# A change to a kernel

A Trainium2 kernel in raw Bass. Each change is traced through the code before it is run; then its result is given, and at the end why.

## The kernel

This version passes the check below. Parts that the changes do not touch are left out, as marked.

~~~python
from contextlib import ExitStack
import numpy as np
import concourse.bass as bass
from concourse import mybir
F32 = mybir.dt.float32
BF16 = mybir.dt.bfloat16
I32 = mybir.dt.int32
ALU = mybir.AluOpType
ACT = mybir.ActivationFunctionType
AX = mybir.AxisListType
P = 128
D = 256
HEADS, DH = 8, 32
# ... lines 14 to 16 left out
CUTS = 0.04, 0.12, 0.265, 0.30, 0.55
U = 16
REC = 8
PLACE = 7
AW = D + HEADS
XW = D + 2 * HEADS
# ... lines 23 to 37 left out
    def at(self, i, u, back=0):
        q, s = divmod(u - back, self.size)
        j = i + q
        if isinstance(j, int) and not 0 <= self.size * j + s < self.n:
            return None
        return j, s
    def count(self, t, back=0):
        c = self.size * t[0] + t[1] + 1 - back
        return None if isinstance(c, int) and c <= 0 else c
# ... lines 47 to 74 left out
def wait_count(eng, sem, count):
    if count is not None and not (isinstance(count, int) and count <= 0):
        eng.wait_ge(sem, count)
# ... lines 78 to 88 left out
        _, held = self.eng.bass.values_load_multi_w_load_instructions(
            self.values[0:1, bass.ds(first + self.ahead, n)], engines=[self.eng.engine], min_val=0, max_val=self.max_val,
            skip_runtime_bounds_check_because="the lists hold at most NB buckets' places, offsets up to EP - P and counts of tiles and pairs")
# ... lines 92 to 105 left out
        self.NB = -(-n_nodes // P)
# ... lines 107 to 116 left out
def constants(nc, c, ctx):
    sh = c.sh
    sb = lambda name, shape, dt: ctx.enter_context(nc.sbuf_tensor(name, shape, dt))
    c.iota = sb("iota", [P, P], F32)
    c.iota_bf = sb("iota_bf", [P, P], BF16)
    c.ident = sb("ident", [P, P], F32)
    c.ident_bf = sb("ident_bf", [P, P], BF16)
# ... lines 124 to 127 left out
    c.before, c.upto = sb("before", [P, P], F32), sb("upto", [P, P], F32)
# ... lines 129 to 132 left out
    with ExitStack() as st:
        sem = lambda name: nc.alloc_semaphore(name)
        made = sem("made")
        block = st.enter_context(nc.Block())
# ... lines 137 to 169 left out
        def _(dve):
            nc.vector.memset(c.x[:, sh.NB - 1, :], 0.0)
class Edges:
    def __init__(self, nc, c, kind, ctx):
        sh = c.sh
        sb = lambda name, shape, dt=F32: ctx.enter_context(nc.sbuf_tensor(f"{name}_{kind}", shape, dt))
        self.kind = kind
        self.rec = sb("rec", [P, sh.COLS, REC])
# ... lines 178 to 180 left out
def list_stage(nc, c, edges, other=None, first=0, end=0):
    sh = c.sh
    NB, ND, COLS, NT = sh.NB, sh.ND, sh.COLS, sh.NT
    kind = edges.kind
    by_dst = kind == "dst"
    rec, key, begins = edges.rec, edges.key, edges.begins
    nb = c.counts[kind]
    own = sh.E - (P - 1) * COLS
    with ExitStack() as st:
        sb = lambda name, shape, dt=F32: st.enter_context(nc.sbuf_tensor(f"{name}_{kind}", shape, dt))
        sem = lambda name: nc.alloc_semaphore(f"{name}_{kind}")
# ... lines 192 to 197 left out
        allone, incl, whole = sb("allone", [P, COLS]), sb("incl", [P, COLS]), sb("whole", [P, COLS])
# ... lines 199 to 211 left out
        block = st.enter_context(nc.Block())
# ... lines 213 to 223 left out
        def _(sp):
            sp.wait_ge(zeroed, 2)
            load(sp, *((dst_i, c.dst_in) if by_dst else (src_i, c.src_in)), 1, 0, key_in)
            if by_dst:
                load(sp, next_i, c.dst_in, 1, 1, rest_in)
            else:
                full = (sh.NB - 1) * P
                sp.dma_start(c.x[:, 0:sh.NB - 1, :],
                             c.x_in[0:full, :].rearrange("(i p) d -> p i d", p=P)).then_inc(x_in, 16)
                sp.dma_start(c.x[0:sh.LAST, sh.NB - 1, :], c.x_in[full:sh.N, :]).then_inc(x_in, 16)
                sp.wait_ge(x_in, 32)
            sp.wait_ge(key_in, 48)
            if by_dst:
                sp.wait_ge(recorded, 1)
                sp.dma_start(edges.to.rearrange("(p n) w -> p (n w)", p=P), rec[:, :, :].rearrange("p n w -> p (n w)")).then_inc(written, 16)
                sp.wait_ge(written, 16)
        @block.scalar
        def _(act):
            act.wait_ge(zeroed, 2)
            load(act, *((src_i, c.src_in) if by_dst else (dst_i, c.dst_in)), 1, 0, rest_in)
            load(act, third, c.attr_in if by_dst else c.type_in, 3 if by_dst else 1, 0, rest_in)
            act.wait_ge(rest_in, 48 * (3 if by_dst else 2))
        @block.gpsimd
        def _(pool):
            nc.gpsimd.iota((src_i if by_dst else dst_i)[:, :], pattern=[[1, COLS]], base=0, channel_multiplier=0)
            nc.gpsimd.memset(third[:, :], 0.0 if by_dst else 0).then_inc(zeroed, 1)
            if by_dst:
                nc.gpsimd.iota(tile_no[:, :], pattern=[[1, NT]], base=0, channel_multiplier=0,
                               allow_small_or_imprecise_dtypes=True)
            nc.gpsimd.memset(begins[:, :], 0.0).then_inc(begun, 1)
            scatter.run(pool)
# ... lines 255 to 352 left out
def place_stage(nc, c, edges):
    sh = c.sh
    NB, COLS = sh.NB, sh.COLS
    kind = edges.kind
    with ExitStack() as st:
        sb = lambda name, shape, dt=F32: st.enter_context(nc.sbuf_tensor(f"{name}_{kind}", shape, dt))
        sem = lambda name: nc.alloc_semaphore(f"{name}_{kind}")
        pos, same = sb("pos", [P, COLS]), sb("own", [P, 4, COLS], BF16)
        psG = [st.enter_context(nc.psum_tensor(f"psG{k}_{kind}", [P, 1024], F32)) for k in range(4)]
        masked, ranked, raised, padded = sem("masked_here"), sem("ranked_here"), sem("raised"), sem("padded_here")
        block = st.enter_context(nc.Block())
        col_halves = ((0, 512), (512, COLS)) if COLS > 512 else ((0, COLS),)
        @block.gpsimd
        def _(pool):
            nc.gpsimd.iota(pos[:, :], pattern=[[1, COLS]], base=int(AWAY), channel_multiplier=COLS,
                           allow_small_or_imprecise_dtypes=True).then_inc(padded, 1)
            pool.wait_ge(padded, 1)
            nc.gpsimd.affine_select(out=pos[:, :], in_=pos[:, :], compare_op=ALU.is_ge, fill=0.0,
                                    base=-sh.E, pattern=[[1, COLS]], channel_multiplier=COLS).then_inc(padded, 1)
        @block.vector
        def _(dve):
            for d in range(NB + 2):
                if d < NB:
                    wait_count(dve, ranked, d - 3)
                    nc.vector.tensor_scalar(same[:, d % 4, :], edges.key[:, :], float(d), None, ALU.is_equal).then_inc(masked, 1)
                if d == 2:
                    dve.wait_ge(padded, 2)
                if d >= 2:
                    dve.wait_ge(ranked, d - 1)
                    wait_count(dve, raised, d - 2)
                    nc.vector.tensor_tensor(pos[:, :], pos[:, :], psG[(d - 2) % 4][:, 0:COLS], ALU.max).then_inc(raised, 1)
            dve.wait_ge(raised, NB)
            nc.vector.tensor_scalar(edges.rec[:, :, PLACE:PLACE + 1].bitcast(I32).rearrange("p n a -> p (n a)"), pos[:, :],
                                    -AWAY, None, ALU.add)
        @block.tensor
        def _(pe):
            for d in range(NB):
                wait_count(pe, raised, d - 3)
                ps = psG[d % 4]
                for a, z in col_halves:
                    nc.tensor.matmul(ps[:, a:z], c.digit_of[0:64 + NB, d:d + 1].to_broadcast([64 + NB, P]),
                                     edges.begins[0:64 + NB, a:z], start=True, stop=False, skip_group_check=True)
                pe.wait_ge(masked, d + 1)
                for a, z in col_halves:
                    last = nc.tensor.matmul(ps[:, a:z], c.rank_of[:, :], same[:, d % 4, a:z],
                                            start=False, stop=True, skip_group_check=True)
                last.then_inc(ranked, 1)
        @block.scalar
        def _(act):
            act.wait_ge(raised, NB)
        @block.sync
        def _(sp):
            sp.wait_ge(raised, NB)
# ... lines 406 to 432 left out
        def _(pool):
            scatter.run(pool)
def edge_pass(nc, c, kind, table, width, index_word, mode):
    sh = c.sh
    NT = sh.NT
# ... lines 438 to 443 left out
    with ExitStack() as st:
        sb = lambda name, shape, dt: st.enter_context(nc.sbuf_tensor(f"{name}_{nm}", shape, dt))
        pt = lambda name, shape=(P, 512): st.enter_context(nc.psum_tensor(f"{name}_{nm}", list(shape), F32))
        sem = lambda name: nc.alloc_semaphore(f"{name}_{nm}")
        rec = sb("recs", [P, U, REC], F32)
# ... lines 449 to 456 left out
        rec_in = [sem(f"rec_in{s}") for s in range(U)]
        row_in = [sem(f"row_in{s}") for s in range(U)]
        hots, sums, added, start = sem("hots"), sem("sums"), sem("added"), sem("start")
        cleared = sem("cleared")
        if mode == "attend":
# ... lines 462 to 464 left out
            turned, hotTs, nodes, ws, msgs, zchain = [sem(x) for x in ("turned", "hotTs", "nodes", "ws", "msgs", "zchain")]
            psF = [pt("psF0"), pt("psF1")]
# ... lines 467 to 480 left out
        def fours(t):
            return U // 4 * t[0] + t[1] // 4 + 1
        def fours_before(t, back):
            n = fours(t) - back
            return None if isinstance(n, int) and n <= 0 else n
# ... lines 486 to 490 left out
        block = st.enter_context(nc.Block())
# ... lines 492 to 528 left out
        def _(dve):
# ... lines 530 to 567 left out
            def one_hot(i, u):
# ... lines 569 to 572 left out
                iota = c.iota_bf if mode == "max" else c.iota
# ... lines 574 to 645 left out
        def _(act):
# ... lines 647 to 658 left out
            if mode == "attend":
                def step(i, u):
# ... lines 661 to 666 left out
                    if (t := ring.at(i, u, 2)) is not None:
                        act.wait_ge(turned, ring.count(t))
                        wait_count(act, nodes, ring.count(t, 4))
                        nc.scalar.copy(hotT[:, t[1] % 4, :], psF[t[1] % 2][:, 0:P]).then_inc(hotTs, 1)
                def beside(i, u):
                    if u == 4:
                        wait_count(act, joined, 2 * i)
                        nc.scalar.activation(h[:, 0, :], c.x[:, bass.ds(i, 1), :].rearrange("p a d -> p (a d)"), ACT.Relu,
                                             bias=c.nbias[:, bass.ds(i, 1)], scale=c.rstd[:, bass.ds(i, 1)]).then_inc(hs, 1)
# ... lines 676 to 687 left out
        def _(pe):
            def gather_sum(i, u, back, rows, ready):
# ... lines 690 to 692 left out
                for s_, n_ in ready(t):
                    pe.wait_ge(s_, n_)
                wait_count(pe, added, ring.count(t, banks))
                nc.tensor.matmul(psS[t[1] % banks][:, 0:cols], hot[:, t[1], :], rows(t), start=True, stop=True).then_inc(sums, 1)
            if mode == "attend":
                places = Places(nc.tensor, c.node_i, ring, NODE_LAG, sh.NB * 2 * HEADS)
                def step(i, u):
# ... lines 700 to 712 left out
                    if (t := ring.at(i, u)) is not None:
                        pe.wait_ge(hots, fours(t))
                        wait_count(pe, hotTs, ring.count(t, 2))
                        nc.tensor.transpose(psF[u % 2][:, 0:P], hot[:, u, :], c.ident[:, :]).then_inc(turned, 1)
# ... lines 717 to 732 left out
class PairTables:
    def __init__(self, nc, c, kind, st, shared):
        sb = lambda name, shape, dt=F32: st.enter_context(nc.sbuf_tensor(f"{name}_of_{kind}", shape, dt))
        sem = lambda name: nc.alloc_semaphore(f"{name}_of_{kind}")
        sh = c.sh
# ... lines 738 to 742 left out
        self.first, self.last = sb("first", [P, 1]), sb("last", [P, 1])
        self.cut, self.pairs, self.upto = sb("cut", [P, 1]), sb("pairs", [P, 1]), sb("upto", [P, 1])
        self.past, self.over, self.at, self.at_i = sb("past", [P, sh.NT]), sb("over", [P, sh.NT]), sb("at", [P, sh.NT]), sb("at_i", [P, sh.NT], I32)
        self.chain, self.begun, self.cuts, self.ended, self.listed, self.summed, self.told = [
            sem(x) for x in ("chain", "begun", "cuts", "ended", "listed", "summed", "told")]
    def dve(self, dve):
        nc, c, NB, NT = self.nc, self.c, self.c.sh.NB, self.c.sh.NT
# ... lines 750 to 756 left out
        def link(instruction):
            linked[0] += 1
            instruction.then_inc(self.chain, 1)
# ... lines 760 to 770 left out
        link(nc.vector.scalar_tensor_tensor(self.cut[0:NB, :], nb[0:NB, :], 0.0, self.low[0:NB, :], ALU.is_gt, ALU.mult))
        nc.vector.scalar_tensor_tensor(self.pairs[0:NB, :], self.last[0:NB, :], self.first[0:NB, 0:1], self.cut[0:NB, :],
                                       ALU.subtract, ALU.add).then_inc(self.cuts, 1)
# ... lines 774 to 779 left out
        for k, (a, z) in enumerate(self.halves):
            bucket, cuts, ends = self.ps[k][:, 0:z - a], self.ps[2 + k][:, 0:z - a], self.ps[4 + k][:, 0:z - a]
            nc.vector.tensor_scalar(base_f[:, a:z], bucket, float(P), None, ALU.mult)
            nc.vector.tensor_scalar(table[0:1, ahead + a:ahead + z], bucket[0:1, :], float(XW), None, ALU.mult)
            nc.vector.scalar_tensor_tensor(done[:, a:z], ends[0:1, :], 1.0, self.tile_no[0:1, a:z], ALU.add, ALU.add)
            link(nc.vector.tensor_tensor(self.at[:, a:z], self.tile_no[:, a:z], cuts, ALU.subtract))
# ... lines 786 to 792 left out
    def tensor(self, pe, free):
        nc, c, NB = self.nc, self.c, self.c.sh.NB
# ... lines 795 to 799 left out
        nc.tensor.matmul(psX[0:NB, 8:9], c.upto[0:NB, 0:NB], self.pairs[0:NB, 0:1], start=True, stop=True).then_inc(self.ended, 1)
        pe.wait_ge(self.listed, 1)
        for k, (a, z) in enumerate(self.halves):
            nc.tensor.matmul(self.ps[k][:, 0:z - a], c.ones[0:NB, :], self.past[0:NB, a:z], start=True, stop=True)
            nc.tensor.matmul(self.ps[2 + k][:, 0:z - a], self.cut[0:NB, 0:1].to_broadcast([NB, P]), self.past[0:NB, a:z],
                             start=True, stop=True)
            nc.tensor.matmul(self.ps[4 + k][:, 0:z - a], self.cut[0:NB, 0:1].to_broadcast([NB, P]), self.over[0:NB, a:z],
                             start=True, stop=True).then_inc(self.summed, 1)
def pair_stage(nc, c, edges, first, end):
    sh = c.sh
# ... lines 810 to 823 stand in the diff
            of_dst.tensor(pe, None)
            of_src.tensor(pe, of_dst)
        @block.vector
# ... lines 827 to 832 stand in the diff
    share = SHARE[mode]
    tiles, pairs, shared = Ring(sh.COLS, U), Ring(sh.NT, U), Ring(sh.NT // share, U // share)
    base_f, words, done = c.pair_base[kind], c.pair_table[kind], c.done[kind]
    rec_d = c.rec_dst if kind == "dst" else c.rec_src
    lag, got_lag = LAG[mode], GOT_LAG[mode]
    mlp = mode == "edge_mlp"
    nm = f"{mode}_{index_word}_{kind}"
    cols = D if mlp else D + 1
    with ExitStack() as st:
        sb = lambda name, shape, dt: st.enter_context(nc.sbuf_tensor(f"{name}_{nm}", shape, dt))
        pt = lambda name, shape=(P, 512): st.enter_context(nc.psum_tensor(f"{name}_{nm}", list(shape), F32))
        sem = lambda name: nc.alloc_semaphore(f"{name}_{nm}")
        tile_rec = sb("tile_rec", [P, U, REC], F32)
        rec = sb("recs", [P, U, REC], F32)
# ... lines 847 to 850 left out
        rec_in = [sem(f"rec_in{s}") for s in range(U)]
        row_in = [sem(f"row_in{s}") for s in range(U)]
        landed, rels, hots, sums, added, start, cleared = [
            sem(x) for x in ("landed", "rels", "hots", "sums", "added", "start", "cleared")]
# ... lines 855 to 868 stand in the diff
        banks = 3 if mlp else 4
        psS = [pt(f"psS{k}") for k in range(banks)]
        def bank_back(t):
            if banks == 4:
                return 4
            return {0: 1, 1: 4, 2: 4}.get(t[1], 3)
        def fours(t):
            return U // 4 * t[0] + t[1] // 4 + 1
        def fours_before(t, back):
            n = fours(t) - back
            return None if isinstance(n, int) and n <= 0 else n
# ... lines 880 to 894 stand in the diff
                if (t := tiles.at(i, u)) is not None:
                    if tiles.at(i, u, U) is not None:
# ... lines 897 to 900 left out
                    sp.dma_start(tile_rec[:, u, :], rec_d[bass.ds(P * (tiles.count(t) - 1), P), :]).then_inc(tile_in[u], 16)
                if (t := tiles.at(i, u, AHEAD)) is not None:
# ... lines 903 to 914 stand in the diff
                pool.wait_ge(start, 1)
            gate = Gate(pool, c.passed["pool"])
            def step(i, u):
                t = tiles.at(i, u)
                pool.wait_ge(tile_in[u], 16 * (t[0] + 1))
                gate.step()
                nc.gpsimd.indirect_dma_start(got[:, u, 0:width], None, table,
                                             bass.IndirectOffsetOnAxis(tile_rec[:, u, index_word:index_word + 1].bitcast(I32), 0)
                                             ).then_inc(row_in[u], 16)
# ... lines 924 to 940 stand in the diff
                needs = Places(nc.vector, (words[96:97, :], got_lag // share), shared, got_lag // share, sh.COLS, least=1)
            def add(i, u):
                if u == 0:
                    places.load(i)
# ... lines 945 to 951 stand in the diff
                here = c.acc[:, :, :].rearrange("p b w -> p (b w)")[:, bass.ds(places.of(u), cols)]
                nc.vector.tensor_tensor(here, here, psS[t[1] % banks][:, 0:cols], ALU.add).then_inc(added, 1)
            def begin(i, u):
                t = pairs.at(i, u)
                if t is None or u % 4:
                    return
                for s_ in range(u, u + 4):
                    dve.wait_ge(rec_in[s_], 16 * (t[0] + 1))
                nc.vector.tensor_tensor(rel[:, u // 4 % 2, :], rec[:, u:u + 4, 1], base_f[:, bass.ds(pairs.count(t) - 1, 4)],
                                        ALU.subtract).then_inc(rels, 1)
            def one_hot(i, u):
                t = pairs.at(i, u)
                if t is None or u % 4:
                    return
                dve.wait_ge(rels, fours(t))
                for k in range(4):
                    last = nc.vector.tensor_scalar(hot[:, u + k, :], c.iota[:, :], rel[:, u // 4 % 2, k:k + 1], None, ALU.is_equal)
                last.then_inc(hots, 1)
            def step(i, u):
                begin(i, u)
                if mlp:
                    if u == 0:
                        slots.load(i)
                        needs.load(i)
                    if (t := pairs.at(i, u, got_lag)) is not None:
                        if not t[1] % share:
                            dve.wait_ge(landed, needs.of(u // share))
                        dve.wait_ge(edged, fours(t))
# ... lines 980 to 982 stand in the diff
                                                psE[t[1] % 4][:, 0:D], ALU.add).then_inc(pres, 1)
                add(i, u)
                one_hot(i, u)
            pairs.run(dve, step, lag=lag)
        @block.scalar
        def _(act):
            head = Places(nc.scalar, (words[32:33, :], EARLY), Ring(sh.NT, EARLY), 0, sh.EP - P)
            offs = Places(nc.scalar, (words[32:33, :], EARLY), pairs, -EARLY, sh.EP - P)
            head.load(0)
            for u in range(EARLY):
                act.dma_start(rec[:, u, :], rec_d[bass.ds(head.of(u), P), :]).then_inc(rec_in[u], 16)
            def fetch(i, u):
                if u == 0:
                    offs.load(i)
                if (t := pairs.at(i, u, -EARLY)) is not None:
                    if (old := pairs.at(i, u, U - EARLY)) is not None:
                        act.wait_ge(hots, fours(old))
# ... lines 1000 to 1022 stand in the diff
                    nc.scalar.activation(msg[:, t[1] % 8, :], pre[:, t[1] % 4, :], ACT.Relu).then_inc(msgs, 1)
# ... lines 1024 to 1035 stand in the diff
                        slots.load(i)
                        needs.load(i)
                    if (t := pairs.at(i, u)) is not None:
                        pe.wait_ge(hots, fours(t))
                        if not u % share:
                            pe.wait_ge(landed, needs.of(u // share))
                        wait_count(pe, added, pairs.count(t, bank_back(t)))
# ... lines 1043 to 1058 stand in the diff
                    pe.wait_ge(msgs, pairs.count(t))
                    pe.wait_ge(hots, fours(t))
                    wait_count(pe, added, pairs.count(t, bank_back(t)))
                    nc.tensor.matmul(psS[t[1] % banks][:, 0:cols], hot[:, t[1], :], msg[:, t[1] % 8, :],
                                     start=True, stop=True).then_inc(sums, 1)
            pairs.run(pe, step, lag=8 if mlp else 0)
# ... lines 1065 to 1068 left out
        last = nc.vector.bn_stats(stats[:, u, :], c.x[:, bass.ds(G * i + u, 1), :].rearrange("p a d -> p (a d)"))
# ... lines 1070 to 1073 left out
        last = nc.vector.bn_aggr(moments[:, u, :], stats[:, u, :])
# ... lines 1075 to 1090 left out
def row(ap, n):
    return ap.rearrange("(a n) -> a n", a=1).to_broadcast([P, n])
def stats_stage(nc, c, edges, first, end):
    sh = c.sh
    ring = Ring(sh.NB, 7)
    nm = "stats"
    with ExitStack() as st:
        sb = lambda name, shape, dt=F32: st.enter_context(nc.sbuf_tensor(f"{name}_{nm}", shape, dt))
        stats, moments = sb("stats", [P, 7, 6]), sb("moments", [P, 7, 2])
        stated = nc.alloc_semaphore(f"stated_{nm}")
        roots = [nc.alloc_semaphore(f"{x}_{nm}") for x in ("begun", "rooted", "ended")]
        scatter = Scatter(nc, c, edges, first, end)
        block = st.enter_context(nc.Block())
        @block.gpsimd
        def _(pool):
            scatter.run(pool)
        @block.vector
        def _(dve):
            gate = Gate(dve, c.passed["dve"])
            def a_round(i):
                norm_steps(nc, c, dve, gate, ring, i, (stats, moments), stated)
            peeled(dve, ring.rounds, a_round)
            norm_ends(nc, c, dve, roots)
        @block.scalar
        def _(act):
            norm_roots(nc, c, act, roots)
def table_stage(nc, c, layer, edges, first, end):
    sh = c.sh
# ... lines 1119 to 1124 left out
    with ExitStack() as st:
        sb = lambda name, shape, dt=F32: st.enter_context(nc.sbuf_tensor(f"{name}_{nm}", shape, dt))
        pt = lambda name: st.enter_context(nc.psum_tensor(f"{name}_{nm}", [P, 512], F32))
        sem = lambda name: nc.alloc_semaphore(f"{name}_{nm}")
# ... lines 1129 to 1136 left out
        w_in, hs, turned, hTs, made, outs = [sem(x) for x in ("w_in", "hs", "turned", "hTs", "made", "outs")]
        left = [sem(f"left{s}") for s in range(SL)]
        scatter = Scatter(nc, c, edges, first, end)
        block = st.enter_context(nc.Block())
        @block.gpsimd
        def _(pool):
            scatter.run(pool)
# ... lines 1144 to 1146 left out
        def _(sp):
            if layer == 0:
                sp.dma_start(w[:, :, :], c.w1t_in[0:D, :].rearrange("(k p) n -> p k n", p=P)).then_inc(w_in, 16)
                sp.dma_start(bias[:, :], row(c.b1_in, D)).then_inc(w_in, 16)
            else:
                for r in range(NREL):
                    sp.dma_start(w[:, :, r * D:(r + 1) * D],
                                 c.wrel_in[r, :, :].rearrange("(k p) n -> p k n", p=P)).then_inc(w_in, 16)
            def step(i, u):
                t = ring.at(i, u)
                T = ring.count(t) - 1
# ... lines 1158 to 1177 left out
        def _(act):
            def step(i, u):
                if (t := ring.at(i, u)) is not None:
                    T = ring.count(t) - 1
                    wait_count(act, turned, ring.count(t, G))
                    nc.scalar.activation(h[:, u, :], c.x[:, bass.ds(T, 1), :].rearrange("p a d -> p (a d)"), ACT.Relu,
                                         bias=c.nbias[:, bass.ds(T, 1)], scale=c.rstd[:, bass.ds(T, 1)]).then_inc(hs, 1)
                if (t := ring.at(i, u, 2)) is not None:
                    act.wait_ge(turned, ring.count(t))
                    wait_count(act, made, ring.count(t, G - 2))
                    nc.scalar.copy(hT[:, t[1], :], psT[t[1] % 2][:, 0:D]).then_inc(hTs, 1)
            ring.run(act, step, lag=2)
        @block.vector
        def _(dve):
            def step(i, u):
                t = ring.at(i, u)
                wait_left(dve, t)
                if layer == 0:
                    dve.wait_ge(w_in, 32)
# ... lines 1197 to 1228 left out
def sage_update(nc, c, edges, first, end):
    sh = c.sh
    G = 7
    ring = Ring(sh.NB, G)
    with ExitStack() as st:
        sb = lambda name, shape, dt=F32: st.enter_context(nc.sbuf_tensor(f"{name}_sage", shape, dt))
        pt = lambda name: st.enter_context(nc.psum_tensor(f"{name}_sage", [P, 512], F32))
        sem = lambda name: nc.alloc_semaphore(f"{name}_sage")
# ... lines 1237 to 1244 left out
        w_in, hns, turned, turned_back, made, rs, sqs, step_, stated = [sem(x) for x in (
# ... lines 1246 to 1249 left out
        block = st.enter_context(nc.Block())
        @block.gpsimd
        def _(pool):
            scatter.run(pool)
        @block.sync
        def _(sp):
            sp.dma_start(w[:, :, :], c.w2t_in.rearrange("(k p) n -> p k n", p=P)).then_inc(w_in, 16)
            sp.wait_ge(w_in, 16)
        @block.scalar
        def _(act):
            def step(i, u):
                if (t := ring.at(i, u)) is not None:
                    T = ring.count(t) - 1
# ... lines 1263 to 1321 left out
def rgcn_update(nc, c):
    sh = c.sh
    G = 7
    ring = Ring(sh.NB, G)
    R = ring.rounds
    with ExitStack() as st:
        sb = lambda name, shape, dt=F32: st.enter_context(nc.sbuf_tensor(f"{name}_rgcn", shape, dt))
        pt = lambda name: st.enter_context(nc.psum_tensor(f"{name}_rgcn", [P, 512], F32))
        sem = lambda name: nc.alloc_semaphore(f"{name}_rgcn")
        flat = lambda ap: ap.rearrange("p a d -> p (a d)")
# ... lines 1332 to 1340 left out
        w_in, w_made, begun, rooted, scaled, normed = [sem(x) for x in ("w_in", "w_made", "begun", "rooted", "scaled", "normed")]
        hs, turned, hTs, made, outs, noted = [sem(x) for x in ("hs", "turned", "hTs", "made", "outs", "noted")]
        left = sem("left")
        block = st.enter_context(nc.Block())
        @block.sync
        def _(sp):
# ... lines 1347 to 1350 left out
            def send(i, u):
                t = ring.at(i, u)
                T = ring.count(t) - 1
# ... lines 1354 to 1362 left out
        def _(act):
# ... lines 1364 to 1368 left out
            def rows(i):
                act.wait_ge(normed, i + 1)
                for s in range(G + 4):
                    if s < G:
                        T = G * i + s
# ... lines 1374 to 1391 left out
        def _(dve):
# ... lines 1393 to 1402 left out
            def spreads(i):
# ... lines 1404 to 1463 left out
def range_stage(nc, c):
    sh = c.sh
    with ExitStack() as st:
        sb = lambda name, shape, dt=F32: st.enter_context(nc.sbuf_tensor(f"{name}_range", shape, dt))
        sem = lambda name: nc.alloc_semaphore(f"{name}_range")
# ... lines 1469 to 1472 left out
        block = st.enter_context(nc.Block())
        by_head = c.node[:, 0:sh.NB, 0:HEADS].rearrange("p b h -> p h b")
        @block.gpsimd
        def _(pool):
            pool.wait_ge(tops, 3)
            nc.gpsimd.partition_all_reduce(every[:, :], most[:, :], P, bass.bass_isa.ReduceOp.max).then_inc(alls, 1)
        @block.vector
        def _(dve):
            nc.vector.tensor_reduce(most[:, 0:HEADS], by_head, AX.X, ALU.max).then_inc(tops, 1)
            nc.vector.tensor_reduce(most[:, HEADS:2 * HEADS], by_head, AX.X, ALU.min).then_inc(tops, 1)
            dve.wait_ge(tops, 2)
            nc.vector.tensor_scalar(most[:, HEADS:2 * HEADS], most[:, HEADS:2 * HEADS], -1.0, None, ALU.mult).then_inc(tops, 1)
            dve.wait_ge(alls, 1)
            nc.vector.tensor_tensor(span[:, :], every[:, 0:HEADS], every[:, HEADS:2 * HEADS], ALU.add).then_inc(chain, 1)
            nc.vector.tensor_reduce(c.peak[:, :], every[:, 0:HEADS], AX.X, ALU.max)
            nc.vector.tensor_copy(c.top[:, :, 0:HEADS], every[:, 0:HEADS].unsqueeze(1).to_broadcast([P, sh.NB + 1, HEADS]))
            dve.wait_ge(chain, 1)
            nc.vector.tensor_reduce(widest[:, :], span[:, :], AX.X, ALU.max).then_inc(chain, 1)
            dve.wait_ge(chain, 2)
            nc.vector.tensor_scalar(c.wide[:, :], widest[0:1, :], SPAN, None, ALU.is_gt)
def attention_guard(nc, c):
    sh = c.sh
    with ExitStack() as st:
        sb = lambda name, shape, dt=F32: st.enter_context(nc.sbuf_tensor(f"{name}_guard", shape, dt))
        m, z = sb("m", [P, sh.NB, HEADS]), sb("z", [P, sh.NB, HEADS])
        most, every, low = sb("most", [P, 1]), sb("every", [P, 1]), sb("low", [P, 1])
        chain, zs, mosts, alls = [nc.alloc_semaphore(f"{x}_guard") for x in ("chain", "zs", "mosts", "alls")]
        block = st.enter_context(nc.Block())
# ... lines 1501 to 1503 left out
        def _(pool):
            pool.wait_ge(mosts, 1)
            nc.gpsimd.partition_all_reduce(every[:, :], most[:, :], P, bass.bass_isa.ReduceOp.max).then_inc(alls, 1)
# ... lines 1507 to 1528 left out
        def _(act):
            act.wait_ge(zs, 1)
            nc.scalar.activation(c.own[:, :, :], z[:, :, :], ACT.Exp)
def attention_update(nc, c):
    sh = c.sh
    G = 7
    R = sh.NB // G
    HERE = 5
    N = sh.N
    with ExitStack() as st:
        sb = lambda name, shape, dt=F32: st.enter_context(nc.sbuf_tensor(f"{name}_gat", shape, dt))
        pt = lambda name: st.enter_context(nc.psum_tensor(f"{name}_gat", [P, 512], F32))
        sem = lambda name: nc.alloc_semaphore(f"{name}_gat")
# ... lines 1542 to 1544 left out
        mean, scale = sb("mean", [P, D]), sb("scale", [P, D])
# ... lines 1546 to 1554 left out
        block = st.enter_context(nc.Block())
# ... lines 1556 to 1559 left out
        def _(sp):
            for to, of in ((bias, c.bias2_in), (gamma, c.gamma_in)):
                sp.dma_start(to[:, :], row(of, D)).then_inc(par_in, 16)
            for T in range(sh.NB):
                rows = sh.LAST if T == sh.NB - 1 else P
                sp.wait_ge(outs, T + 1)
                sp.dma_start(c.htab[P * T:P * T + rows, :], out[0:rows, T % G, :]).then_inc(left[T % G], 16)
            sp.wait_ge(par_in, 32)
            for s in range(G):
                sp.wait_ge(left[s], 16 * R)
        @block.vector
        def _(dve):
# ... lines 1572 to 1607 left out
            def spreads(g):
# ... lines 1609 to 1653 left out
        def _(pe):
            def over_nodes(ps, source, ready, phase, done):
                for g in range(R):
                    pe.wait_ge(ready, g + 1)
                    for s in range(HERE, G):
                        rows = sh.LAST if G * g + s == sh.NB - 1 else P
                        nc.tensor.matmul(ps[:, 0:D], c.ones[0:rows, :], source(g)[0:rows, s, :], start=(g == 0 and s == HERE),
                                         stop=False, skip_group_check=True).then_inc(added, 1)
                    pe.wait_ge(folded, R * phase + g + 1)
                    last = nc.tensor.matmul(ps[:, 0:D], c.ones[:, :], some[:, g, :], start=False, stop=(g == R - 1), skip_group_check=True)
                    if g < R - 1:
                        last.then_inc(added, 1)
                last.then_inc(done, 1)
            over_nodes(psM, group, rowed, 0, summed)
            over_nodes(psV, lambda g: sq[:, g % 2, :, :], squared, 1, varied)
def gcn_output(nc, c):
    sh = c.sh
    G = 7
    ring = Ring(sh.NB, G)
    with ExitStack() as st:
        sb = lambda name, shape, dt=F32: st.enter_context(nc.sbuf_tensor(f"{name}_gcn", shape, dt))
        pt = lambda name: st.enter_context(nc.psum_tensor(f"{name}_gcn", [P, 512], F32))
        sem = lambda name: nc.alloc_semaphore(f"{name}_gcn")
# ... lines 1677 to 1681 left out
        w_in, scaled, turned, aTs, made, ys, zs, outs = [sem(x) for x in (
            "w_in", "scaled", "turned", "aTs", "made", "ys", "zs", "outs")]
        left = [sem(f"left{s}") for s in range(G)]
        block = st.enter_context(nc.Block())
        flat = lambda ap: ap.rearrange("p a d -> p (a d)")
        @block.sync
        def _(sp):
            sp.dma_start(w[:, :, :], c.w3_in.rearrange("(k p) n -> p k n", p=P)).then_inc(w_in, 16)
            sp.dma_start(bias[:, :], row(c.bias3_in, D)).then_inc(w_in, 16)
            def step(i, u):
                t = ring.at(i, u)
                T = ring.count(t) - 1
                rows = sh.LAST if isinstance(T, int) and T == sh.NB - 1 else P
                sp.wait_ge(outs, ring.count(t))
                sp.dma_start(c.out[bass.ds(P * T, rows), :], z[0:rows, u, :]).then_inc(left[u], 16)
            ring.run(sp, step)
            sp.wait_ge(w_in, 32)
            for s in range(G):
                sp.wait_ge(left[s], 16 * ring.rounds)
        @block.scalar
        def _(act):
            def step(i, u):
                if (t := ring.at(i, u)) is not None:
                    T = ring.count(t) - 1
                    wait_count(act, turned, ring.count(t, G))
                    nc.scalar.activation(a[:, u, :], flat(c.acc[:, bass.ds(T, 1), 0:D]), ACT.Copy,
                                         scale=c.dinv[:, bass.ds(T, 1)]).then_inc(scaled, 1)
                if (t := ring.at(i, u, 2)) is not None:
                    act.wait_ge(turned, ring.count(t))
                    wait_count(act, made, ring.count(t, G - 2))
                    nc.scalar.copy(aT[:, t[1], :], psT[t[1] % 2][:, 0:D]).then_inc(aTs, 1)
            ring.run(act, step, lag=2)
        @block.tensor
        def _(pe):
            pe.wait_ge(w_in, 32)
            def step(i, u):
                if (t := ring.at(i, u)) is not None:
# ... lines 1719 to 1722 left out
                    last.then_inc(turned, 1)
# ... lines 1724 to 1732 left out
        def _(dve):
            dve.wait_ge(w_in, 32)
            def step(i, u):
# ... lines 1736 to 1744 left out
                if (t := ring.at(i, u, 4)) is not None:
                    dve.wait_ge(zs, ring.count(t))
                    nc.vector.tensor_tensor(z[:, t[1], :], z[:, t[1], :], flat(c.x[:, bass.ds(ring.count(t) - 1, 1), :]),
# ... lines 1748 to 1751 left out
        self.sh = sh
def stage(nc, build, *args):
    with nc.cleanup_on_exit():
        build(nc, *args)
def gnn_stack(nc, x_in, src_in, dst_in, attr_in, type_in, w1t_in, b1_in, w2t_in, wrel_in, bias1_in, watt_in,
              att_src_in, att_dst_in, bias2_in, gamma_in, beta_in, w3_in, bias3_in, out):
    sh = Shapes(x_in.shape[0], src_in.shape[0])
    c = Core(sh)
    c.x_in, c.src_in, c.dst_in, c.attr_in, c.type_in = x_in, src_in, dst_in, attr_in, type_in
    c.w1t_in, c.b1_in, c.w2t_in = w1t_in, b1_in, w2t_in
# ... lines 1762 to 1768 left out
    with ExitStack() as ctx:
        sb = lambda name, shape, dt=F32: ctx.enter_context(nc.sbuf_tensor(name, shape, dt))
# ... lines 1771 to 1780 left out
        c.passed = {e: ctx.enter_context(nc.semaphore(f"passed_{e}")) for e in ("sp", "dve", "pool")}
        constants(nc, c, ctx)
        rounds = sh.COLS // U
        with ExitStack() as by_src:
            of_src = Edges(nc, c, "src", by_src)
            stage(nc, list_stage, c, of_src)
            stage(nc, place_stage, c, of_src)
            cut = [round(rounds * share) for share in CUTS]
            stage(nc, stats_stage, c, of_src, 0, cut[0])
            stage(nc, table_stage, c, 0, of_src, cut[0], cut[1])
            with ExitStack() as by_dst:
                of_dst = Edges(nc, c, "dst", by_dst)
                stage(nc, list_stage, c, of_dst, of_src, cut[1], cut[2])
                with nc.If(nc.values_load(c.unsorted[0:1, 0:1], min_val=0, max_val=sh.E) != 0):
# ... lines 1795 to 1802 stand in the diff
        c.acc = sb("sums", [P, sh.NB + 1, XW])
        c.top, c.node = sb("top", [P, sh.NB + 1, 2 * HEADS]), sb("node", [P, sh.NB + 1, 2 * HEADS])
        c.peak = sb("peak", [P, 1])
        c.own = sb("own", [P, sh.NB, HEADS])
        c.dinv = sb("dinv", [P, sh.NB])
        stage(nc, pair_pass, c, "src", c.xtab, D, 0, "plain")
        stage(nc, rgcn_update, c)
        stage(nc, range_stage, c)
        with nc.If(nc.values_load(c.wide[0:1, 0:1], min_val=0, max_val=1) != 0):
            stage(nc, edge_pass, c, "dst", c.stab, HEADS, 0, "max")
        nc.all_engine_barrier()
        stage(nc, attention_guard, c)
        stage(nc, edge_pass, c, "dst", c.gtab, AW, 0, "attend")
        stage(nc, attention_update, c)
        stage(nc, pair_pass, c, "src", c.htab, D, 2, "plain")
        stage(nc, gcn_output, c)
def kernel(x, src, dst, edge_attr_3, edge_type_8, L0_gnn_W1, L0_gnn_b1, L0_gnn_W2, L1_gnn_weight, L1_gnn_bias,
# ... lines 1820 to 1822 left out
    arrays = {
        "x_in": x, "src_in": src, "dst_in": dst, "attr_in": np.asarray(edge_attr_3).reshape(-1), "type_in": edge_type_8,
        "w1t_in": np.asarray(L0_gnn_W1).T, "b1_in": L0_gnn_b1, "w2t_in": np.asarray(L0_gnn_W2).T,
# ... lines 1826 to 1831 left out
    args = {k: nc.dram_tensor(k, v.shape, mybir.dt.from_np(v.dtype), kind="ExternalInput").ap() for k, v in arrays.items()}
# ... lines 1833 to 1836 left out
~~~

## The check

Each version is built for the chip and then run in the instruction-level simulator with its race detector on. The run must end, and the outputs must be finite and agree with the reference within bounds. A version can fail by a data race, a semaphore race, a deadlock, NaN or inf, wrong values, a read of memory that it has not written, or a refusal by the build. The simulator fills memory that was never written with NaN and refuses most reads of bytes that still belong to an earlier tile.

## Change 1, to the kernel above

~~~diff
--- before.py
+++ after.py
@@ -810,14 +810,38 @@
     with ExitStack() as st:
         tile_no = st.enter_context(nc.sbuf_tensor("tile_no_pairs", [P, sh.NT], F32))
         ps = [st.enter_context(nc.psum_tensor(f"ps{k}_pairs", [P, 512], F32)) for k in range(7)]
-        numbered = nc.alloc_semaphore("numbered_pairs")
+        w_part = st.enter_context(nc.sbuf_tensor("w_part", [3, 3, D], BF16))
+        w_rest = st.enter_context(nc.sbuf_tensor("w_rest", [3, D], F32))
+        w1b = st.enter_context(nc.sbuf_tensor("w1b", [3, D], F32))
+        numbered, w_in, w_split, w_laid, padded = [nc.alloc_semaphore(f"{x}_pairs") for x in (
+            "numbered", "w_in", "w_split", "w_laid", "padded")]
         of_dst, of_src = PairTables(nc, c, "dst", st, (tile_no, ps)), PairTables(nc, c, "src", st, (tile_no, ps))
         scatter = Scatter(nc, c, edges, first, end)
         block = st.enter_context(nc.Block())
+        @block.sync
+        def _(sp):
+            sp.dma_start(w1b[:, :], c.w1t_in[D:D + 3, :]).then_inc(w_in, 16)
+            sp.wait_ge(padded, 1)
+            sp.wait_ge(w_split, 5)
+            for k in range(4):
+                for j in range(3):
+                    for i in range(3):
+                        r = 32 * k + 9 * j + 3 * i
+                        sp.dma_start(c.w27[r:r + 3, :], w_part[:, j, :]).then_inc(w_laid, 16)
+            sp.wait_ge(w_laid, 36 * 16)
+        @block.scalar
+        def _(act):
+            blank = c.iota[:, :].unsqueeze(1)
+            flat = c.acc[:, :, :].rearrange("p b w -> p (b w)")
+            whole = (sh.NB + 1) * XW // P
+            nc.scalar.activation(flat[:, 0:whole * P].rearrange("p (n q) -> p n q", q=P), blank.to_broadcast([P, whole, P]), ACT.Copy,
+                                 scale=0.0)
+            nc.scalar.activation(flat[:, whole * P:], c.iota[:, 0:(sh.NB + 1) * XW - whole * P], ACT.Copy, scale=0.0)
         @block.gpsimd
         def _(pool):
             nc.gpsimd.iota(tile_no[:, :], pattern=[[1, sh.NT]], base=0, channel_multiplier=0,
                            allow_small_or_imprecise_dtypes=True).then_inc(numbered, 1)
+            nc.gpsimd.memset(c.w27[:, :], 0.0).then_inc(padded, 1)
             scatter.run(pool)
         @block.tensor
         def _(pe):
@@ -827,6 +851,15 @@
         def _(dve):
             dve.wait_ge(numbered, 1)
             of_dst.dve(dve)
+            dve.wait_ge(w_in, 16)
+            for n, instruction in enumerate((
+                    lambda: nc.vector.tensor_copy(w_part[:, 0, :], w1b[:, :]),
+                    lambda: nc.vector.tensor_tensor(w_rest[:, :], w1b[:, :], w_part[:, 0, :], ALU.subtract),
+                    lambda: nc.vector.tensor_copy(w_part[:, 1, :], w_rest[:, :]),
+                    lambda: nc.vector.tensor_tensor(w_rest[:, :], w_rest[:, :], w_part[:, 1, :], ALU.subtract),
+                    lambda: nc.vector.tensor_copy(w_part[:, 2, :], w_rest[:, :]))):
+                instruction().then_inc(w_split, 1)
+                dve.wait_ge(w_split, n + 1)
             of_src.dve(dve)
 def pair_pass(nc, c, kind, table, width, index_word, mode):
     sh = c.sh
@@ -855,16 +888,14 @@
         if mlp:
             spread = sb("spread", [P, 2, 4, 32], BF16)
             feat = sb("feat", [P, 2, P], BF16)
-            w27 = sb("w27", [P, D], BF16)
-            w_part = sb("w_part", [3, 3, D], BF16)
-            w_rest = sb("w_rest", [3, D], F32)
             msg = sb("msg", [P, 8, D], F32)
             pre = sb("pre", [P, 4, D], F32)
-            w1b = sb("w1b", [3, D], F32)
-            turned, feats, edged, pres, msgs, w_in = [sem(x) for x in ("turned", "feats", "edged", "pres", "msgs", "w_in")]
-            spreads, w_split, w_laid, padded = sem("spreads"), sem("w_split"), sem("w_laid"), sem("padded")
+            turned, feats, edged, pres, msgs = [sem(x) for x in ("turned", "feats", "edged", "pres", "msgs")]
+            spreads, padded = sem("spreads"), sem("padded")
+            w27 = c.w27
             psF = st.enter_context(nc.psum_tensor(f"psF_{nm}", [P, 1024], BF16))
             psE = [pt(f"psE{k}") for k in range(4)]
+            mix = lambda t: psE[t[1] % 4][:, D * (t[1] // 4 % 2):D * (t[1] // 4 % 2 + 1)]
         used = pres if mlp else sums
         banks = 3 if mlp else 4
         psS = [pt(f"psS{k}") for k in range(banks)]
@@ -880,15 +911,6 @@
         block = st.enter_context(nc.Block())
         @block.sync
         def _(sp):
-            if mlp:
-                sp.dma_start(w1b[:, :], c.w1t_in[D:D + 3, :]).then_inc(w_in, 16)
-                sp.wait_ge(padded, 2)
-                sp.wait_ge(w_split, 5)
-                for k in range(4):
-                    for j in range(3):
-                        for i in range(3):
-                            r = 32 * k + 9 * j + 3 * i
-                            sp.dma_start(w27[r:r + 3, :], w_part[:, j, :]).then_inc(w_laid, 16)
             gate = Gate(sp, c.passed["sp"])
             pairs_of = Places(nc.sync, (done, 0), tiles, U, sh.NT, least=1)
             def step(i, u):
@@ -903,12 +925,9 @@
                     sp.wait_ge(row_in[t[1]], 16 * (t[0] + 1))
                     sp.sem_inc(landed, 1)
             tiles.run(sp, step, lag=AHEAD)
-            if mlp:
-                sp.wait_ge(w_laid, 36 * 16)
         @block.gpsimd
         def _(pool):
             if mlp:
-                nc.gpsimd.memset(w27[:, :], 0.0).then_inc(padded, 1)
                 nc.gpsimd.memset(spread[:, :, :, :], 0.0).then_inc(padded, 1)
             else:
                 nc.gpsimd.memset(got[:, :, D:D + 1], 1.0).then_inc(start, 1)
@@ -924,17 +943,8 @@
             tiles.run(pool, step)
         @block.vector
         def _(dve):
-            if mlp:
-                dve.wait_ge(w_in, 16)
-                for n, instruction in enumerate((
-                        lambda: nc.vector.tensor_copy(w_part[:, 0, :], w1b[:, :]),
-                        lambda: nc.vector.tensor_tensor(w_rest[:, :], w1b[:, :], w_part[:, 0, :], ALU.subtract),
-                        lambda: nc.vector.tensor_copy(w_part[:, 1, :], w_rest[:, :]),
-                        lambda: nc.vector.tensor_tensor(w_rest[:, :], w_rest[:, :], w_part[:, 1, :], ALU.subtract),
-                        lambda: nc.vector.tensor_copy(w_part[:, 2, :], w_rest[:, :]))):
-                    instruction().then_inc(w_split, 1)
-                    dve.wait_ge(w_split, n + 1)
-            nc.vector.memset(c.acc[:, :, :], 0.0).then_inc(cleared, 1)
+            if not mlp:
+                nc.vector.memset(c.acc[:, :, :], 0.0).then_inc(cleared, 1)
             places = Places(nc.vector, (words[0:1, :], lag), pairs, lag, sh.NB * XW)
             if mlp:
                 slots = Places(nc.vector, (words[64:65, :], got_lag), pairs, got_lag, (U - 1) * AW)
@@ -945,7 +955,7 @@
                 t = pairs.at(i, u, lag)
                 if t is None:
                     return
-                if isinstance(t[0], int) and t == (0, 0):
+                if not mlp and isinstance(t[0], int) and t == (0, 0):
                     dve.wait_ge(cleared, 1)
                 dve.wait_ge(sums, pairs.count(t))
                 wait_count(dve, added, pairs.count(t, 1))
@@ -980,7 +990,7 @@
                         wait_count(dve, msgs, pairs.count(t, 4))
                         nc.vector.tensor_tensor(pre[:, t[1] % 4, :],
                                                 got[:, :, :].rearrange("p s w -> p (s w)")[:, bass.ds(slots.of(u), D)],
-                                                psE[t[1] % 4][:, 0:D], ALU.add).then_inc(pres, 1)
+                                                mix(t), ALU.add).then_inc(pres, 1)
                 add(i, u)
                 one_hot(i, u)
             pairs.run(dve, step, lag=lag)
@@ -1000,23 +1010,29 @@
                         if mlp:
                             act.wait_ge(spreads, fours(old))
                     act.dma_start(rec[:, t[1], :], rec_d[bass.ds(offs.of(u), P), :]).then_inc(rec_in[t[1]], 16)
+            def spread_out(t):
+                for s_ in range(t[1], t[1] + 4):
+                    act.wait_ge(rec_in[s_], 16 * (t[0] + 1))
+                wait_count(act, turned, fours_before(t, 2))
+                parts = rec[:, t[1]:t[1] + 4, :].bitcast(BF16)[:, :, 4:13]
+                nc.scalar.copy(spread[:, t[1] // 4 % 2, :, 0:27].rearrange("p s (j r) -> p s j r", r=9),
+                               parts.unsqueeze(2).to_broadcast([P, 4, 3, 9])).then_inc(spreads, 1)
+            def turned_back(t):
+                act.wait_ge(turned, fours(t))
+                wait_count(act, edged, fours_before(t, 2))
+                nc.scalar.copy(feat[:, t[1] // 4 % 2, :], psF[:, 0:P]).then_inc(feats, 1)
             if mlp:
-                act.wait_ge(padded, 2)
+                act.wait_ge(padded, 1)
+                spread_out((0, 0))
+                turned_back((0, 0))
             def step(i, u):
                 fetch(i, u)
                 if not mlp:
                     return
-                if (t := pairs.at(i, u)) is not None and t[1] % 4 == 0:
-                    for s_ in range(t[1], t[1] + 4):
-                        act.wait_ge(rec_in[s_], 16 * (t[0] + 1))
-                    wait_count(act, turned, fours_before(t, 2))
-                    parts = rec[:, t[1]:t[1] + 4, :].bitcast(BF16)[:, :, 4:13]
-                    nc.scalar.copy(spread[:, t[1] // 4 % 2, :, 0:27].rearrange("p s (j r) -> p s j r", r=9),
-                                   parts.unsqueeze(2).to_broadcast([P, 4, 3, 9])).then_inc(spreads, 1)
-                if (t := pairs.at(i, u, 1)) is not None and t[1] % 4 == 0:
-                    act.wait_ge(turned, fours(t))
-                    wait_count(act, edged, fours_before(t, 2))
-                    nc.scalar.copy(feat[:, t[1] // 4 % 2, :], psF[:, 0:P]).then_inc(feats, 1)
+                if (t := pairs.at(i, u, -4)) is not None and t[1] % 4 == 0:
+                    spread_out(t)
+                if (t := pairs.at(i, u, -3)) is not None and t[1] % 4 == 0:
+                    turned_back(t)
                 if (t := pairs.at(i, u, 5)) is not None:
                     act.wait_ge(pres, pairs.count(t))
                     wait_count(act, sums, pairs.count(t, 8))
@@ -1024,12 +1040,17 @@
             pairs.run(act, step, lag=5 if mlp else 0)
         @block.tensor
         def _(pe):
-            if mlp:
-                pe.wait_ge(w_laid, 36 * 16)
-            else:
+            if not mlp:
                 slots = Places(nc.tensor, (words[64:65, :], got_lag), pairs, got_lag, (U - 1) * AW)
                 needs = Places(nc.tensor, (words[96:97, :], got_lag // share), shared, got_lag // share, sh.COLS, least=1)
                 flat = got[:, :, :].rearrange("p s w -> p (s w)")
+            def turn(t):
+                pe.wait_ge(spreads, fours(t))
+                wait_count(pe, feats, fours_before(t, 1))
+                nc.tensor.transpose(psF[:, 0:P], spread[:, t[1] // 4 % 2, :, :].rearrange("p s r -> p (s r)"),
+                                    c.ident_bf[:, :]).then_inc(turned, 1)
+            if mlp:
+                turn((0, 0))
             def step(i, u):
                 if not mlp:
                     if u == 0:
@@ -1043,16 +1064,13 @@
                         nc.tensor.matmul(psS[t[1] % banks][:, 0:cols], hot[:, t[1], :], flat[:, bass.ds(slots.of(u), cols)],
                                          start=True, stop=True).then_inc(sums, 1)
                     return
-                if (t := pairs.at(i, u)) is not None and u % 4 == 0:
-                    pe.wait_ge(spreads, fours(t))
-                    wait_count(pe, feats, fours_before(t, 1))
-                    nc.tensor.transpose(psF[:, 0:P], spread[:, u // 4 % 2, :, :].rearrange("p s r -> p (s r)"),
-                                        c.ident_bf[:, :]).then_inc(turned, 1)
+                if (t := pairs.at(i, u, -4)) is not None and t[1] % 4 == 0:
+                    turn(t)
                 if (t := pairs.at(i, u, 4)) is not None and t[1] % 4 == 0:
                     pe.wait_ge(feats, fours(t))
-                    wait_count(pe, pres, pairs.count(t, 1))
+                    wait_count(pe, pres, pairs.count(t, 5))
                     for k in range(4):
-                        last = nc.tensor.matmul(psE[k][:, 0:D], feat[32 * k:32 * k + 32, t[1] // 4 % 2, :],
+                        last = nc.tensor.matmul(mix((t[0], t[1] + k)), feat[32 * k:32 * k + 32, t[1] // 4 % 2, :],
                                                 w27[32 * k:32 * k + 32, :], start=True, stop=True)
                     last.then_inc(edged, 1)
                 if (t := pairs.at(i, u, 8)) is not None:
@@ -1795,8 +1813,8 @@
                     stage(nc, place_stage, c, of_dst)
                     stage(nc, scatter_stage, c, of_dst, 0, rounds)
                 nc.all_engine_barrier()
-            stage(nc, pair_stage, c, of_src, cut[2], cut[3])
-            with nc.sbuf_tensor("sage_sums", [P, sh.NB + 1, XW], F32) as c.acc:
+            with nc.sbuf_tensor("sage_sums", [P, sh.NB + 1, XW], F32) as c.acc, nc.sbuf_tensor("w27", [P, D], BF16) as c.w27:
+                stage(nc, pair_stage, c, of_src, cut[2], cut[3])
                 stage(nc, pair_pass, c, "dst", c.ptab, D, 0, "edge_mlp")
                 stage(nc, sage_update, c, of_src, cut[3], cut[4])
             stage(nc, table_stage, c, 1, of_src, cut[4], rounds)
~~~

### Trace

1. The diff in order.
 - `pair_stage` gains `w_part`, `w_rest`, `w1b`, four semaphores, a sync block (loads `w1b`, 36 row DMAs into `c.w27`), a scalar block (zeroes `c.acc`), a Pool memset of `c.w27`, and the five-step split on Vector.
 - `pair_pass` loses the same weight work. `w27` becomes `c.w27`, and `mix` names one of two 256-column halves of `psE[k]`.
 - For mlp, the memset of `c.acc` and its `cleared` wait go.
 - Vector reads `mix(t)` instead of `psE[..][:, 0:D]`.
 - Scalar runs `spread_out` 4 pairs ahead and `turned_back` 3 ahead, with a prologue for (0, 0). `padded` falls to 1.
 - Tensor runs `turn` 4 ahead with a prologue, and the mix matmul waits `pairs.count(t, 5)` on `pres` instead of 1.
 - The caller opens `c.acc` and `c.w27` around `pair_stage`.

2. Weights. Are the bytes of `w27` written under that name before the matmul? Pool's memset increments `padded`, and sync waits `padded` 1 and `w_split` 5 before the DMAs. It ends on `sp.wait_ge(w_laid, 36 * 16)`, and 4·3·3 = 36. Row r tops out at 96+18+6 = 120, so rows stay inside 128. `w_part` is complete at `w_split` 5, since each split step waits for the one before it. `w1b` is guarded by `w_in` 16. The DMAs have all landed when the stage ends, so `pair_pass` reads finished rows.

3. Zeroing `c.acc`. Scalar writes `Copy` with scale 0.0 of `c.iota`, a finite constant, so the product is 0. The two writes cover `0:whole*P` and the rest of the flat row, and the remainder is under 128 columns of iota. If (NB+1)·272 were a multiple of 128 the second slice would be empty, but NB is set by a size not printed, so this is not charged. The stage ends before `pair_pass`, so the removed `cleared` wait has a substitute. `sage_sums` is opened before `pair_stage`, under the same name the later stages use. The other buffers are small and the full SBUF total cannot be formed.

4. Scalar and Tensor prologue: can it deadlock? Scalar issues the first EARLY record fetches, waits `padded` 1 (Pool's spread memset), then `spread_out((0, 0))` waits `rec_in[0..3]` and sets `spreads` to 1. Tensor's `turn((0, 0))` waits `spreads` 1, with feats count 0 skipped, and sets `turned` to 1. `turned_back` waits `turned` 1 and sets `feats` to 1. This closes if EARLY is at least 4; its value is not printed.

5. Steady trips. Number pairs globally.
 - Scalar step 0: `spread_out(4)` needs `turned` ≥ 0. Step 1: `turned_back(4)` needs `turned` 2, from Tensor step 0.
 - Tensor step 4: `turn(8)` needs `spreads` 3 (Scalar step 4) and `feats` 2 (Scalar step 1). Then the mix of group 0 needs `feats` 1, and `edged` becomes 1.
 - Scalar step 5: `turned_back(8)` needs `turned` 3 and `edged` 1, both from Tensor step 4.
 - Tensor step 8: `turn(12)` needs `feats` 3, from Scalar step 5. The sum of pair 0 needs `msgs` 1, also Scalar step 5.
 No cycle appears. `spread_out` at step v wants records v+4 to v+7, fetched if EARLY is at least 7; the value is on an omitted line. At the end, `at` returns None for integer rounds past n; how `run` peels rounds is omitted.

6. Buffer reuse.
 - `spread` half g%2: `spread_out` waits `turned` ≥ g-1, so group g-2 is already transposed.
 - `feat` half g%2: `turned_back` waits `edged` ≥ g-1, so group g-2's matmuls are done.
 - `psF` is single: `turn` of group g waits `feats` ≥ g, so Scalar's copy of group g-1 is done before the write.
 - `rec` slots: the fetch still waits `hots` and `spreads` of the old pair.
 All closed.

7. The psE halves. For group g starting at T = 4g, `mix` gives columns 0:256 for even g and 256:512 for odd. A [P, 512] F32 tile is 2048 bytes, exactly one bank, so both halves share bank k. Data reuse: `wait_count(pe, pres, pairs.count(t, 5))` is `pres` ≥ T+1-5 = T-4, so pairs 0 to T-5 are read and group g-2 has left this half. The bytes are safe.

8. Question: may Vector read one half of bank k while Tensor writes the other? Take T = 8, group 2, Tensor step 12. It waits `feats` 3 and `pres` ≥ 4, meaning pairs 0 to 3 have been read. It then writes columns 0:256 of `psE[0]` to `psE[3]`. Pairs 4 to 7 (group 1) sit in columns 256:512 of those banks, and Vector may read them any time after `edged` ≥ 2, set at Tensor step 8.

9. Could something else order those reads ahead of the write? Before the mix at step 12, Tensor's previous steps did sums up to pair 3, each behind `msgs` ≥ pair+1. Pair 3 needs `msgs` 4, hence `pres` 4. That says nothing of pairs 4 to 7. `feats` 3 needs `turned` and `edged` only. `turn(16)` at the same step needs `spreads` 5, which follows `turned` 3 and Scalar's program order. Scalar at step 12 has passed its step 11, whose message activation is for pair 6 and waits `pres` ≥ 7. So `spreads` 5 does order pairs 4 to 6.

10. Step 9 is therefore refined: `spread_out(16)` runs at Scalar step 12, after step 11's `act.wait_ge(pres, pairs.count(t))` with t = 11-5 = 6, hence `pres` ≥ 7. Tensor's `turn(16)` waits that `spreads` and precedes the mix of group 2. Pairs 0 to 6 are read, leaving pair 7 in `psE[3]`, half 1. The matmul with k = 3 writes `psE[3]`, half 0. Pair 7's read needs Vector's next step; Scalar awaits it only at step 12's tail, after `spread_out`. No printed Tensor wait covers it.

11. General trip: mix at T follows `spreads` for T+8, issued after `pres` ≥ T-1, so pair T-1 in bank 3 stays unordered against the k = 3 matmul. The old wait, `count(t, 1)` = T, covered it. In a late round, without T+8 to turn, the wait on `spreads` for T+8 is missing, leaving more pairs. The Trainium skill's PSUM page states that a Tensor write and a Vector read in one bank and quadrant at once raise `PSUM_COLLISION`, disjoint columns included; all 128 partitions are used here.

12. Weighing. Weights, zeroing, prologue and double buffers hold on the printed lines. The unordered pair, Vector's read of pair T-1 and Tensor's k = 3 write in the same bank, recurs each group from the third. It touches different bytes, so values would not show it first; a bank conflict is the expected report. The forecast is a race by bank conflict, with some doubt because only a narrow overlap remains in the steady rounds.

Verdict before the run: it fails with a data race (chance of passing: 30 in 100).

### Result

The version failed with a data race.

~~~text
PsumBankConflict: PSUM bank conflict (core 0): PE WRITE(psE3_edge_mlp_0_dst) and the earlier DVE READ(psE3_edge_mlp_0_dst) both use PSUM bank 4, partitions 0-31, and nothing orders them: the earlier instruction is DVE instruction #481 and engine PE is only synchronized with DVE instructions through #480.
Prior Instruction I-7196 : DVE TensorTensor out=[dt.float32@pre_edge_mlp_0_dst_set+768:[[1024, 128], [1, 256]]] in=[dt.float32@got_edge_mlp_0_dst_set:R[DVE_tmp_7199][[4224, 128], [1, 256]], dt.float32@psE3_edge_mlp_0_dst_set:[[512, 128], [1, 256]]] op=AluOpType.add  update:S[pres_edge_mlp_0_dst]++1
Current Instruction I-9070 :  PE Matmult out=[dt.float32@psE3_edge_mlp_0_dst_set+256:[[512, 128], [1, 256]]] in=[dt.bfloat16@w27_set+24576:[[256, 32], [1, 256]], dt.bfloat16@feat_edge_mlp_0_dst_set+24704:[[256, 32], [1, 128]]] start_tensor_calc=True stop_tensor_calc=True tile_size=(32, 128) tile_position=(96, 0)  update:S[edged_edge_mlp_0_dst]++1
~~~

## Trying a fix

Step 11 found it: `pairs.count(t, 5)` leaves pair T-1 unread. PE I-9070 writes `psE3` at +256 for an odd group; DVE #481 reads the other half, pe synchronized only through #480. The repair must have `pres` reach T, so restore `pairs.count(t, 1)`.

~~~diff
--- before.py
+++ after.py
@@ -1069,5 +1069,5 @@
                 if (t := pairs.at(i, u, 4)) is not None and t[1] % 4 == 0:
                     pe.wait_ge(feats, fours(t))
-                    wait_count(pe, pres, pairs.count(t, 5))
+                    wait_count(pe, pres, pairs.count(t, 1))
                     for k in range(4):
                         last = nc.tensor.matmul(mix((t[0], t[1] + k)), feat[32 * k:32 * k + 32, t[1] // 4 % 2, :],
~~~

With `pres` at T, every earlier read of all four `psE` banks precedes the four matmuls, in late rounds too. The risk is a cycle: Scalar's `turned_back` at step v now reaches `pres` v-5, which its message at step v-1 already awaited, so it is held no further. Vector's side keeps the order of the kernel above. A later fault hidden by this stop, such as in the last round's look-ahead, remains possible. Chance of passing: 85 in 100.

The patched version passed the check.

The pass confirms that `pres` ≥ T before the mix orders the reported read, and that no later fault stood behind it in the simulator; the patched version was not run on a chip. The patch cures the fault. It gives up the overlap between `mix` halves, which now serve nothing. The wait is wider than the k = 0 to 2 matmuls need: `pairs.count(t, 4 - k)` inside the loop would fit each bank, untested.

## Why change 1 failed

The deciding rule is from the PSUM page of the Trainium skill: TensorE writing and VectorE reading one bank and quadrant at once collide, even at disjoint columns. A wait that frees the bytes of one half therefore does not free the bank. Before the change, `pairs.count(t, 1)`, which is T, put every earlier read ahead of the writes. On a chip, that page gives `PSUM_COLLISION` and wrong data where the accesses overlap.

The trace in hindsight. Steps 7, 10 and 11 decided it and hold: the bytes are safe, the bank is shared, and pair T-1 is unordered against the k = 3 matmul.

One step is false. Step 12 says "recurs each group from the third"; the second group is already exposed. At T = 4, Tensor step 8, `turn(12)` needs `spreads` 4 from Scalar step 8, after step 7's `pres` ≥ 3, so pair 3 is unordered. The reported write belongs to an odd group, so it is not the T = 8 trip worked in steps 8 to 10.

Steps 4 and 5 rested on the omitted value of EARLY and the omitted `run`, and step 3 on an unprinted NB. The patched version keeps the prologue, the look-ahead and the zeroing, and its run met no fault there.

To carry over. When a change splits one PSUM bank into two buffers and relaxes the wait to match, check that every access by another engine anywhere in that bank and quadrant, not just in the writer's own half, is still ordered against the write, by a direct wait or through a chain of them.
